# A change to a kernel

A Trainium2 kernel in raw Bass. Each change is traced through the code before it is run; then its result is given, and at the end why.

## The inputs

From the reference program:

~~~python
kernel_name = 'mk_vit_tower_postln_d1_tok_img256_r4_991035'
~~~

The reference program's inputs, by name, type and shape:

~~~text
x: float32 [16, 3, 128, 128]
L0_tok_conv_w: float32 [64, 3, 16, 16]
L0_tok_conv_b: float32 [64]
L0_tok_ln_w: float32 [64]
L0_tok_ln_b: float32 [64]
L0_tok_qkv_w: float32 [192, 64]
L0_tok_qkv_b: float32 [192]
L0_tok_proj_w: float32 [64, 64]
L0_tok_proj_b: float32 [64]
L0_tok_ff_w1: float32 [256, 64]
L0_tok_ff_b1: float32 [256]
L0_tok_ff_w2: float32 [64, 256]
L0_tok_ff_b2: float32 [64]
L0_attn_Wq: float32 [64, 64]
L0_attn_bq: float32 [64]
L0_attn_Wk: float32 [64, 64]
L0_attn_bk: float32 [64]
L0_attn_Wv: float32 [64, 64]
L0_attn_bv: float32 [64]
L0_attn_beta: float32 [2]
L0_ffn_ln1_w: float32 [64]
L0_ffn_ln2_w: float32 [64]
L0_ffn_wq: float32 [64, 64]
L0_ffn_wk: float32 [32, 64]
L0_ffn_wv: float32 [32, 64]
L0_ffn_wo: float32 [64, 64]
L0_ffn_router_w: float32 [8, 64]
L0_ffn_w1: float32 [8, 170, 64]
L0_ffn_w2: float32 [8, 64, 170]
L0_ffn_w3: float32 [8, 170, 64]
~~~

## The kernel

This version passes the check below. Parts that the changes do not touch are left out, as marked.

~~~python
import math
from contextlib import ExitStack
import concourse.bass as bass
from concourse import mybir
ALU = mybir.AluOpType
ACT = mybir.ActivationFunctionType
AX = mybir.AxisListType.X
F32 = mybir.dt.float32
F32R = mybir.dt.float32r
BF16 = mybir.dt.bfloat16
P = 128
B, C, IMG, PATCH = 16, 3, 128, 16
GRID = IMG // PATCH
N = GRID * GRID
D = 64
HALF = 64
COLS = B * N * D // P
HC = COLS // 2
KCH = C * PATCH * PATCH // P
# ... lines 20 to 23 left out
FH, FHD, FKV = 4, 16, 2
NE, HID = 8, 170
REST = HID - P
PER_REST = P // REST
RESTS = -(-NE // PER_REST)
CH = RESTS + NE
UPBUF = 3
def experts_of(chunk):
    if chunk < RESTS:
        return range(chunk * PER_REST, min((chunk + 1) * PER_REST, NE))
    return range(chunk - RESTS, chunk - RESTS + 1)
DOWN_AT = [D * n for n in range(CH + 1)]
EPS = 1e-5
EPS_RMS = 1e-6
XW = 2 * COLS + D
# ... lines 39 to 50 left out
    at = 0
# ... lines 52 to 56 left out
def build(nc, x0, x1, pack_a, pack_b, pack_c, pack_d, pack_e, out):
    with ExitStack() as ctx:
        def sb(name, shape, dt=F32):
            return ctx.enter_context(nc.sbuf_tensor(name, shape, dt))
        made = {}
        def sem(name):
            if name not in made:
                made[name] = ctx.enter_context(nc.semaphore(name))
            return made[name]
        idle_bf = sb("idle_bf", [P, 512], BF16)
        PS = ctx.enter_context(nc.psum_tensor("PS", [P, 8, 512], F32))
# ... lines 68 to 70 left out
        up_w = sb("up_w", [P, 2 * CH * P])
# ... lines 72 to 74 left out
        def a(name):
            return A[:, columns(PACK_A, name)]
        def b(name):
            return Bp[:, columns(PACK_B, name)]
        def c(name):
            return Cp[:, columns(PACK_C, name)]
        shared_x = sb("shared_x", [P, KCH * XW])
        shared_f = sb("shared_f", [P, 4 * COLS])
# ... lines 83 to 85 left out
        kf = sb("kf", [P, COLS])
        emb = kf
        means = sb("means", [P, DOWN_AT[CH] // D])
        squares = sb("squares", [P, COLS])
        normed = sb("normed", [P, COLS])
        sq_sums = sb("sq_sums", [P, 8])
        std = sb("std", [P, 8])
        rstd = sb("rstd", [P, 8])
        std_rms = sb("std_rms", [P, 8])
# ... lines 95 to 98 left out
        pos_b = sb("pos_b", [P, N])
        proj_bias = sb("proj_bias", [P, 1])
        h0 = sb("h0", [P, COLS])
        hidden = shared_f[:, :].rearrange("q (m s c) -> q m s c", m=2, s=2)
        f1 = sb("f1", [P, COLS])
# ... lines 104 to 114 left out
        bias = sb("bias", [P, N])
        q2_bias = sb("q2_bias", [P, 1])
        q2 = qf
        k2 = sb("k2", [P, COLS])
# ... lines 119 to 139 left out
        h45 = attended
# ... lines 141 to 146 left out
        hh = shared_h[:, 0:CH * 2 * COLS].rearrange("q (c s t) -> q c s t", c=CH, s=2)
# ... lines 148 to 150 left out
        few = {k: sb("r_" + k, [P, 8]) for k in
               ("top", "sum", "first_rank", "second", "second_rank", "total", "total_eps", "rtotal")}
        route_parts = sb("route_parts", [P, 4, 4, 2, 2 * NE])
# ... lines 154 to 163 stand in the diff
            n = CONSTS.index(value)
            return consts[:, n:n + 1]
        def tiles(t):
            return t[:, :].rearrange("q (t d) -> q t d", d=D)
        def half(t, g):
            return t[:, g * HC:(g + 1) * HC]
        def vo_part(h2, p, g):
            return vo[HALF * h2:HALF * h2 + HALF, p, 4 * g:4 * g + 4, :, h2, 0:HD]
        def vo3_part(h2, p, g):
            return vo3[HALF * h2:HALF * h2 + HALF, p, 4 * g:4 * g + 4, :, h2, 0:FHD]
        SCORE_BANKS = (6, 2)
# ... lines 175 to 184 stand in the diff
        PARTS_AT = 5
        ROUTE_AT = 6
# ... lines 187 to 189 left out
        FFN1_BANKS = (6, 1)
        block = ctx.enter_context(nc.Block())
        @block.sync
        def _(sp):
            for n in range(KCH // 2):
                sp.dma_start(x0_sb[:, n, :], x0[n]).then_inc(sem(f"x_loaded0_{n}"), 16)
            sp.dma_start(A[:, :], pack_a).then_inc(sem("pack_a_loaded"), 16)
            for n in range(KCH // 2):
                sp.dma_start(x1_sb[:, n, :], x1[n]).then_inc(sem(f"x_loaded1_{n}"), 16)
            sp.dma_start(Bp[:, :], pack_b).then_inc(sem("pack_b_loaded"), 16)
# ... lines 200 to 205 stand in the diff
                sp.dma_start(rows[0][:, 2 * g:2 * g + 2], tiles(out_sb).rearrange("q (u s) d -> q u s d", s=2)[:, 2 * g:2 * g + 2, 0])\
                    .then_inc(sem("stored"), 16)
            sp.wait_ge(sem("stored"), 64)
        @block.tensor
        def _(pe):
            mm, tp = nc.tensor.matmul, nc.tensor.transpose
            ident = a("ident")
# ... lines 213 to 215 left out
            def conv_products(g, n):
                pe.wait_ge(sem(f"x_loaded{g}_{n}"), 16)
                piece = x1_sb if g else x0_sb
                for k in range(2):
                    for s in range(2):
                        m = mm(PS[HALF * s:HALF * s + HALF, 4 + g, 0:HC], x0_sb[:, n, PAIR + k * D:PAIR + (k + 1) * D],
# ... lines 222 to 228 stand in the diff
                    t = mm(PS[:, CENTRED_BANKS[g], (u % 2) * P:(u % 2 + 1) * P], emb[:, u * P:(u + 1) * P], a("centring"),
                           start=True, stop=True)
# ... lines 231 to 252 left out
            def values(src, w, wide, bank, g):
                for u in (2 * g, 2 * g + 1):
                    at = (u % 2) * 2 * wide
                    t = mm(PS[:, bank, at:at + 2 * wide], src[:, u * P:(u + 1) * P], w, start=True, stop=True)
# ... lines 257 to 263 stand in the diff
                values(f1, b("wv"), D, 4 + g, g).then_inc(sem("v1_mm"), 1)
            def scores1(w):
# ... lines 266 to 285 left out
            def mix1(w):
# ... lines 287 to 291 left out
                for s in range(2):
                    r = slice(HALF * s, HALF * s + HALF)
                    for ch in range(4):
                        at = ((w % 4) * 4 + ch) * wide
# ... lines 296 to 299 left out
            def mixed_to_features(name, bank, g):
                pe.wait_ge(sem(name + "_divided"), g + 1)
                for w in range(4 * g, 4 * g + 4):
                    for s in range(2):
                        r = slice(HALF * s, HALF * s + HALF)
                        t = mm(PS[r, bank, (w % 4) * N:(w % 4 + 1) * N], on[r, w, :], ident[r, r], start=True, stop=True)
                t.then_inc(sem(name + "_back"), 1)
            def project1(g):
# ... lines 308 to 314 stand in the diff
            conv_products(0, 1)
            stay_awake(1, 3)
# ... lines 317 to 325 left out
            mm(PS[:, 2, 0:1], b("proj"), b("bv"), start=True, stop=True).then_inc(sem("proj_bv"), 1)
# ... lines 327 to 329 left out
            ffn_down("ffn1", 0, FFN1_BANKS[0])
            stay_awake(1, 3)
# ... lines 332 to 338 stand in the diff
            ffn_down("ffn1", 1, FFN1_BANKS[1])
            scores1(1)
# ... lines 341 to 362 left out
            def turn2(g):
                pe.wait_ge(sem("att2_shifted"), g + 1)
                for u in (2 * g, 2 * g + 1):
                    t = tp(PS[:, 4 * g + 1, (u % 2) * P:(u % 2 + 1) * P], s2_shift[:, u * P:(u + 1) * P], ident)
                t.then_inc(sem("att2_turned"), 1)
            pe.wait_ge(sem("pack_c_loaded"), 16)
            for g in range(2):
                pe.wait_ge(sem("h3_ready"), g + 1)
# ... lines 371 to 377 stand in the diff
                   start=True, stop=True, skip_group_check=True)
                pe.wait_ge(sem("k2_dve"), g + 1)
# ... lines 380 to 390 left out
            def mix2(g):
                pe.wait_ge(sem("v2_ready"), g + 1)
                pe.wait_ge(sem("att2_probs"), g + 1)
                for u in (2 * g, 2 * g + 1):
                    for s in range(2):
                        for p in range(2):
                            r = slice(HALF * p, HALF * p + HALF)
                            at = ((u % 2) * 2 + s) * (D + 1)
# ... lines 399 to 403 left out
            values(h3, c("av"), D, 2, 0).then_inc(sem("v2_mm"), 1)
            turn2(1)
            values(h3, c("av"), D, 6, 1).then_inc(sem("v2_mm"), 1)
# ... lines 407 to 424 left out
            def scores3(g, hg):
# ... lines 426 to 428 left out
                for w in range(4 * g, 4 * g + 4):
                    for s in range(2):
                        rows = slice(HALF * s + 32 * hg, HALF * s + 32 * hg + 32)
# ... lines 432 to 442 left out
            def mix3(i):
# ... lines 444 to 448 left out
                for w in range(4 * g, 4 * g + 4):
                    for s in range(2):
                        r = slice(HALF * s, HALF * s + HALF)
                        at = ((w % 4) * FKV + ch) * wide
# ... lines 453 to 495 left out
            def router_products():
                pe.wait_ge(sem("router_made"), 3)
                for t8 in range(8):
                    u, s = t8 // 2, t8 % 2
                    t = mm(PS[:, LOGITS_BANK, t8 * 2 * NE:(t8 + 1) * 2 * NE], xf[:, u // 2, s, (u % 2) * P:(u % 2 + 1) * P],
# ... lines 501 to 511 stand in the diff
                pe.wait_ge(sem("xf_ready1"), g + 1)
            pe.wait_ge(sem("up_split"), 2)
            half_ready(0)
            for n in range(2 * CH):
# ... lines 516 to 529 left out
                for v in range(2):
                    at = (2 * ch + v) * P
# ... lines 532 to 534 left out
            def expert_down(e, bank, tok):
                pe.wait_ge(sem("hh_ready"), CH + RESTS + e + 1)
                ch = RESTS + e
                for s in range(2):
                    t = mm(PS[HALF * s:HALF * s + HALF, bank, tok], down_w[:, DOWN_AT[ch]:DOWN_AT[ch] + D], hh[:, ch, s, tok],
                           start=True, stop=True)
                t.then_inc(sem("down_mm"), 1)
            def rests_down(g):
                pe.wait_ge(sem("expert_weighted"), 5 + g)
                tok = slice(g * HC, (g + 1) * HC)
                for ch in range(RESTS):
                    for s in range(2):
                        t = mm(PS[HALF * s:HALF * s + HALF, REST_BANKS[g], tok], down_w[:, DOWN_AT[ch]:DOWN_AT[ch] + D], hh[:, ch, s, tok],
# ... lines 548 to 568 stand in the diff
            spread_rests(0, 0)
            spread_rests(1, 1)
            pe.wait_ge(sem("hh_ready"), 2 * CH - 1)
            spread_routes(0)
            spread_routes(1)
            pe.wait_ge(sem("down_centred"), 1)
            every = slice(0, COLS)
# ... lines 576 to 616 stand in the diff
            def bring_table(func):
                f(table_use[:, :], const(1.0), func)
            def roots(name, dst, factor, eps):
# ... lines 620 to 623 left out
            def gelus(name, u_banks, g, between=None):
                act.wait_ge(sem(name + "_up"), g + 1)
                for m in range(2):
                    if m == 1 and between:
                        between()
# ... lines 629 to 641 stand in the diff
            f(std[:, 0:4], sq_sums[:, 0:4], ACT.Sqrt, scale=1.0 / D, bias=const(EPS)).then_inc(sem("ln0_std"), 1)
            bring_table(ACT.Gelu_apprx_tanh)
# ... lines 644 to 650 stand in the diff
                    t = f(q_groups[:, 4 * g:4 * g + 4, h, :], PS[:, QKV_AT[g][0][0], 0:HC].rearrange("q (w n) -> q w n", n=N), ACT.Identity,
                          scale=b("group_mask")[:, h:h + 1], bias=b("bq")[:, h:h + 1])
# ... lines 653 to 657 left out
            def values1(g):
                act.wait_ge(sem("v1_mm"), g + 1)
                src = PS[HALF:P, 4 + g, 0:HC].rearrange("q (t c e d) -> q t c e d", t=4, c=4, e=2)
# ... lines 661 to 665 left out
            act.wait_ge(sem("vo_set"), 3)
            values1(0)
# ... lines 668 to 674 stand in the diff
                if w >= 2:
                    act.wait_ge(sem("att1_mixed"), w - 1)
# ... lines 677 to 683 left out
            for g in range(2):
                act.wait_ge(sem("att1_back"), g + 1)
# ... lines 686 to 692 stand in the diff
                    .then_inc(sem("q2_act"), 1)
            for g in range(2):
# ... lines 695 to 698 left out
            for g in range(2):
                act.wait_ge(sem("ln1_in"), g + 1)
                f(half(squares, g), half(sum2, g), ACT.Square).then_inc(sem("ln1_squared"), 1)
                at = slice(4 * g, 4 * g + 4)
# ... lines 703 to 717 left out
            def values3(g):
                act.wait_ge(sem("v3_mm"), g + 1)
                for h2_ in range(2):
                    for p in range(2):
                        src = PS[HALF * p:HALF * (p + 1), 3 + 4 * g, 0:P].rearrange(
# ... lines 723 to 757 left out
            for n in range(2 * CH):
# ... lines 759 to 761 left out
                f(gate[:, n % UPBUF, :], PS[:, UP_BANKS[n % UPBUF][0], :], ACT.Silu).then_inc(sem("gated"), 1)
# ... lines 763 to 770 left out
                if n == ROUTE_AT + 3:
                    f(small["silu_minus"][:, :, :], small["shift"][:, :, :], ACT.Silu, bias=const(-1.0))\
                        .then_inc(sem("router_silu"), 1)
# ... lines 774 to 789 stand in the diff
                act.wait_ge(sem("out_normed"), g + 1)
                act.dma_start(rows[1][:, 2 * g:2 * g + 2], tiles(out_sb).rearrange("q (u s) d -> q u s d", s=2)[:, 2 * g:2 * g + 2, 1])\
                    .then_inc(sem("stored"), 16)
# ... lines 793 to 802 stand in the diff
            for h2_ in range(2):
                pool.wait_ge(sem("vo_set"), h2_ + 1)
                g_.memset(vo[HALF * h2_:HALF * h2_ + HALF, :, :, :, h2_, HD:HD + 1], 1.0).then_inc(sem("vo_set"), 1)
            pool.wait_ge(sem("vo_set"), 3)
            g_.memset(vo3[:, :, :, :, :, :], 0.0).then_inc(sem("vo_set"), 1)
            for h2_ in range(2):
                pool.wait_ge(sem("vo_set"), h2_ + 4)
# ... lines 810 to 817 stand in the diff
            g_.tensor_scalar(router_s[:, :], c("router"), a("ln2"), None, ALU.mult).then_inc(sem("router_made"), 1)
            pool.wait_ge(sem("router_made"), 1)
            g_.tensor_copy(router_parts[:, 0], router_s[:, :]).then_inc(sem("router_made"), 1)
            pool.wait_ge(sem("router_made"), 2)
            g_.tensor_tensor(router_parts[:, 1], router_s[:, :], router_parts[:, 0].bitcast(F32),
                             ALU.subtract).then_inc(sem("router_made"), 1)
            g_.tensor_copy(causal_bf[:, :].rearrange("q (t n) -> q t n", t=4),
                           c("causal").unsqueeze(1).to_broadcast([P, 4, 2 * N])).then_inc(sem("masks_made"), 1)
            g_.tensor_copy(ident_bf[:, :], a("ident")).then_inc(sem("masks_made"), 1)
            for g in range(2):
                pool.wait_ge(sem("rope_q"), g + 1)
                g_.tensor_tensor(half(q3, g), half(rope[:, 2], g), half(rope[:, 3], g), ALU.add).then_inc(sem("q3_ready"), 1)
# ... lines 830 to 837 stand in the diff
            g_.tensor_copy(pick[:, :, :].rearrange("k e (s d) -> k e s d", d=D),
                           c("pick").rearrange("k (e s) -> k e s", s=2).unsqueeze(3).to_broadcast([P, NE, 2, D]))\
                .then_inc(sem("masks_made"), 1)
            def pair(dst, x0, x1, op):
# ... lines 842 to 844 left out
            routed, helped = sem("router_step"), sem("router_help")
            pool.wait_ge(routed, 1)
            pair("shift", "logits", spread("top"), ALU.subtract).then_inc(sem("logits_read"), 1)
            pool.wait_ge(routed, 3)
            pair("below1", "rank1", spread("first_rank"), ALU.subtract).then_inc(helped, 1)
            pool.wait_ge(sem("router_silu"), 2)
            pool.wait_ge(routed, 4)
            pair("minus_exp", "silu_minus", small["over_plus"][:, :, :], ALU.mult).then_inc(helped, 1)
            pool.wait_ge(routed, 6)
            pair("more", "others", spread("second"), ALU.subtract).then_inc(helped, 1)
            pool.wait_ge(routed, 8)
            pair("below2", "rank2", spread("second_rank"), ALU.subtract).then_inc(helped, 1)
            pool.wait_ge(helped, 4)
            pair("below", "below1", small["below2"][:, :, :], ALU.mult).then_inc(helped, 1)
            pool.wait_ge(routed, 13)
# ... lines 860 to 877 stand in the diff
                block_sums(name, w, n)
# ... lines 879 to 883 left out
            def invert(name, g, dst, src):
                ts = slice(4 * g, 4 * g + 4)
                ve.wait_ge(sem(name + "_std"), g + 1)
                v.reciprocal(dst[:, ts], src[:, ts]).then_inc(sem(name + "_rstd"), 1)
            def scale(name, g, dst, src, by):
                ts = slice(4 * g, 4 * g + 4)
# ... lines 890 to 892 left out
            def normalised0(g):
                ts = slice(4 * g, 4 * g + 4)
                ve.wait_ge(sem("ln0_rstd"), g + 1)
                v.tensor_tensor(tiles(normed)[:, ts], PS[:, CENTRED_BANKS[g], 0:HC].rearrange("q (t d) -> q t d", d=D),
                                rstd[:, ts].unsqueeze(2).to_broadcast([P, 4, D]), ALU.mult).then_inc(sem("ln0_normed"), 1)
            def place0(g):
                ve.wait_ge(sem("emb_turned"), g + 1)
                v.scalar_tensor_tensor(out=half(h0, g).rearrange("q (w n) -> q w n", n=N),
                                       in0=PS[:, 4 + g, 0:HC].rearrange("q (w n) -> q w n", n=N), scalar=a("ln_w"),
                                       in1=pos_b[:, :].unsqueeze(1).to_broadcast([P, W8 // 2, N]),
                                       op0=ALU.mult, op1=ALU.add).then_inc(sem("ffn1_in"), 1)
            def centre_values2():
                centre("av", c("av"), 2).then_inc(sem("v2_centred"), 1)
                ve.wait_ge(sem("v2_centred"), 1)
                centre("abv", c("abv"), 1).then_inc(sem("v2_centred"), 1)
# ... lines 908 to 917 stand in the diff
                if g == 1:
                    ve.wait_ge(sem("v1_mm"), 2)
                v.tensor_scalar(half(kf, g), PS[:, bank, at:at + HC], b("bk"), None, ALU.add).then_inc(sem("kf_ready"), 1)
# ... lines 921 to 926 left out
            def values1(g):
                ve.wait_ge(sem("v1_mm"), g + 1)
                src = PS[0:HALF, 4 + g, 0:HC].rearrange("q (t c e d) -> q t c e d", t=4, c=4, e=2)
# ... lines 930 to 932 left out
            def shift(name, rows, n):
# ... lines 934 to 937 left out
                v.reduce_max(tops, rows, AX).then_inc(sem(name + "_top"), 1)
# ... lines 939 to 942 left out
            def divide(name, bank, g, heads, size):
# ... lines 944 to 948 left out
                v.tensor_tensor(on[:, 4 * g:4 * g + 4, :].rearrange("q w (h d) -> q w h d", h=heads), mix[:, :, :, 0:size],
# ... lines 950 to 967 stand in the diff
            first_slots1(0, range(3))
# ... lines 969 to 985 left out
                    divide("att1", 4, 0, HEADS, HD)
# ... lines 987 to 993 stand in the diff
                v.scalar_tensor_tensor(out=half(h2, g), in0=PS[:, 2 + g, 0:HC], scalar=proj_bias[:, 0:1],
                                       in1=half(h0, g), op0=ALU.add, op1=ALU.add).then_inc(sem("ffn2_in"), 1)
                up = slice(g * CH * P, (g + 1) * CH * P)
                v.scalar_tensor_tensor(out=up_lo[:, up], in0=up_w[:, up], scalar=a("ln2"), in1=up_hi[:, up].bitcast(F32),
                                       op0=ALU.mult, op1=ALU.subtract).then_inc(sem("up_split"), 1)
# ... lines 999 to 1001 left out
            for g in range(2):
                ve.wait_ge(sem("ffn2_down"), g + 1)
                v.scalar_tensor_tensor(out=half(h3, g), in0=PS[:, 6 + g, 0:HC], scalar=b("ff2_b"),
                                       in1=half(h2, g), op0=ALU.add, op1=ALU.add).then_inc(sem("h3_ready"), 1)
# ... lines 1006 to 1008 left out
            for g in range(2):
                ts = slice(4 * g, 4 * g + 4)
                rows = PS[:, 4 * g, 0:HC].rearrange("q (w n) -> q w n", n=N)
# ... lines 1012 to 1019 left out
                                c("abv").unsqueeze(1).to_broadcast([P, 4, D]), ALU.add).then_inc(sem("v2_ready"), 1)
            less_means("down", down_w[:, :], DOWN_AT[CH] // D).then_inc(sem("down_centred"), 1)
            def divide2(g):
                ts = slice(4 * g, 4 * g + 4)
# ... lines 1024 to 1065 left out
            def normalised(g):
                ts = slice(4 * g, 4 * g + 4)
# ... lines 1068 to 1070 left out
            def low_part(g):
                ts = slice(4 * g, 4 * g + 4)
# ... lines 1073 to 1096 left out
            routes = route_parts[:, :, 2, :]
            routed = sem("router_step")
            helped = sem("router_help")
# ... lines 1100 to 1103 left out
            for n in range(2 * CH):
# ... lines 1105 to 1147 left out
                if n == ROUTE_AT + 9:
                    ve.wait_ge(helped, 5)
                    v.scalar_tensor_tensor(out=small["chosen"][:, :, :], in0=small["below"][:, :, :], scalar=0.0,
                                           in1=small["minus_exp"][:, :, :], op0=ALU.is_equal, op1=ALU.mult).then_inc(routed, 1)
                    ve.wait_ge(routed, 10)
                    sum_of("total", "chosen").then_inc(routed, 1)
                if n == ROUTE_AT + 10:
                    ve.wait_ge(routed, 11)
                    v.scalar_tensor_tensor(out=few["total_eps"][:, :], in0=few["sum"][:, :], scalar=1e-9, in1=few["total"][:, :],
                                           op0=ALU.mult, op1=ALU.add).then_inc(routed, 1)
                    ve.wait_ge(routed, 12)
                    v.reciprocal(few["rtotal"][:, :], few["total_eps"][:, :]).then_inc(routed, 1)
# ... lines 1160 to 1172 stand in the diff
                v.tensor_tensor(hh[0:used, t // 2, t % 2, :], PS[0:used, REST_SPREAD_BANKS[t], :], hh[0:used, t // 2, t % 2, :], ALU.mult)\
# ... lines 1174 to 1210 stand in the diff
        return np.asarray(t[name])
    def both(m):
# ... lines 1213 to 1227 left out
    pos = np.arange(N, dtype=np.float32)[:, None]
# ... lines 1229 to 1233 left out
    pack_a = pack(PACK_A, dict(
        ident=np.eye(P, dtype=np.float32), conv_b=col(w("L0_tok_conv_b")),
# ... lines 1236 to 1276 left out
    down = np.zeros((P, DOWN_AT[CH]), np.float32)
    w2 = w("L0_ffn_w2").transpose(0, 2, 1)
    for ch in range(CH):
        for n, ex in enumerate(experts_of(ch)):
            rows, part = (slice(n * REST, (n + 1) * REST), slice(P, HID)) if ch < RESTS else (slice(0, P), slice(0, P))
# ... lines 1282 to 1301 left out
~~~

## The check

Each version is built for the chip and then run in the instruction-level simulator with its race detector on. The run must end, and the outputs must be finite and agree with the reference within bounds. A version can fail by a data race, a semaphore race, a deadlock, NaN or inf, wrong values, a read of memory that it has not written, or a refusal by the build. The simulator fills memory that was never written with NaN and refuses most reads of bytes that still belong to an earlier tile.

## Change 1, to the kernel above

~~~diff
--- before.py
+++ after.py
@@ -154,10 +154,14 @@
         route_rows = sb("route_rows", [P, COLS], F32R)
         pick = sb("pick", [P, NE, P], F32R)
         pick_rest = sb("pick_rest", [P, 2 * RESTS, PER_REST * REST], F32R)
-        spread_w = up_w[:, 0:4 * COLS].rearrange("q (k c) -> q k c", k=4)
+        route_exact = sb("route_exact", [P, COLS])
+        rest_spread = (shared_f[:, UPBUF * COLS:(UPBUF + 1) * COLS], shared_x[:, (NE + 3) * COLS:(NE + 4) * COLS])
+        def spread_of(e):
+            return up_w[:, e * COLS:(e + 1) * COLS] if e < 5 else shared_x[:, (NE + e - 5) * COLS:(NE + e - 4) * COLS]
         product = shared_x[:, 0:NE * COLS].rearrange("q (e c) -> q e c", e=NE)
         summed = s2
-        total6 = k2
+        total = k2
+        h6 = kf
         out_sb = normed
         CONSTS = (1.0, EPS, EPS_RMS, EPS_RMS * EPS, -1.0)
         def const(value):
@@ -175,10 +179,11 @@
         TURNED_BANKS = ((1, 4), (3, 7))
         UP_BANKS = ((2, 6), (1, 3), (0, 5))
         DOWN_BANKS = (4, 7, 1, 3, 4, 7, 1, 3)
-        REST_SPREAD_BANKS = (1, 3, 2, 6, 2, 6)
+        REST_SPREAD_BANKS = (1, 3, 2, 6)
+        EXACT_AT = 6 * 2 * NE
         LOGITS_BANK = 4
         ROUTED_BANK = 7
-        SPREAD_BANKS = (0, 5, 0, 5, 2, 6, 2, 6)
+        SPREAD_BANKS = (0, 5)
         FINAL_BANKS = (0, 5)
         REST_BANKS = (4, 7)
         HIGH_AFTER = 1
@@ -200,6 +205,22 @@
             sp.dma_start(up_w[:, :], pack_d).then_inc(sem("up_w_loaded"), 16)
             sp.dma_start(Cp[:, :], pack_c).then_inc(sem("pack_c_loaded"), 16)
             sp.dma_start(down_w[:, :], pack_e).then_inc(sem("down_w_loaded"), 16)
+            sp.wait_ge(sem("exact_made"), 1)
+            def send_route(s, e, dst, name):
+                line = EXACT_AT + s * NE + e
+                sp.dma_start(dst, route_exact[line:line + 1, :].unsqueeze(1).to_broadcast([1, dst.shape[0], COLS])).then_inc(sem(name), 16)
+            def send_expert(e):
+                for s in range(2):
+                    send_route(s, e, spread_of(e)[HALF * s:HALF * s + HALF], f"route_sent{min(e, 4 + e // 6 * 2)}")
+            def send_rests(t):
+                for n, e in enumerate(experts_of(t // 2)):
+                    send_route(t % 2, e, rest_spread[t - 4][n * REST:(n + 1) * REST], "rests_sent")
+            send_expert(2)
+            send_expert(3)
+            send_rests(4)
+            send_rests(5)
+            for e in range(4, NE):
+                send_expert(e)
             rows = out.rearrange("(s u p) n d -> s (p n) u d", s=2, p=2)
             for g in range(2):
                 sp.wait_ge(sem("out_normed"), g + 1)
@@ -222,7 +243,7 @@
                                piece[:, n, (2 * k + s) * HC:(2 * k + s + 1) * HC],
                                start=(n == 0 and k == 0), stop=(n == KCH // 2 - 1 and k == 1))
                 if n == KCH // 2 - 1:
-                    m.then_inc(sem(f"conv_summed{g}"), 1)
+                    m.then_inc(sem("conv_summed"), 1)
             def centre_embedding(g):
                 pe.wait_ge(sem(f"emb_ready{g}"), 1)
                 for u in (2 * g, 2 * g + 1):
@@ -257,7 +278,7 @@
                 return t
             def queries_keys1(g):
                 (q_bank, q_at), (k_bank, k_at), _ = QKV_AT[g]
-                pe.wait_ge(sem(f"f1_ready{g}"), 1)
+                pe.wait_ge(sem("f1_ready"), g + 1)
                 mm(PS[:, q_bank, q_at:q_at + HC], b("wq"), half(f1, g), start=True, stop=True).then_inc(sem("q1_mm"), 1)
                 mm(PS[:, k_bank, k_at:k_at + HC], b("wk"), half(f1, g), start=True, stop=True).then_inc(sem("k1_mm"), 1)
             def values1(g):
@@ -308,7 +329,7 @@
                 pe.wait_ge(sem("att1_ready"), g + 1)
                 mm(PS[:, 2 + g, 0:HC], b("proj"), half(attended, g),
                    start=True, stop=True).then_inc(sem("proj_mm"), 1)
-            pe.wait_ge(sem("idle_made"), 1)
+            pe.wait_ge(sem("set_up"), 1)
             stay_awake(7, 3)
             conv_products(0, 0)
             stay_awake(1, 3)
@@ -332,7 +353,7 @@
             queries_keys1(0)
             turn_embedding(1)
             values1(0)
-            pe.wait_ge(sem("proj_bias_made"), 1)
+            pe.wait_ge(sem("biases_made"), 2)
             ffn_up("ffn1", h0, (0, 2), 1)
             pe.wait_ge(sem("vo_set"), 3)
             scores1(0)
@@ -371,7 +392,7 @@
                 cols = slice(g * HC, (g + 1) * HC)
                 mm(PS[:, 4 * g, 0:HC], c("aq"), h3[:, cols], start=True, stop=True).then_inc(sem("q2_mm"), 1)
                 mm(PS[:, 4 * g + 1, 0:HC], c("ak"), h3[:, cols], start=True, stop=True).then_inc(sem("k2_mm"), 1)
-            pe.wait_ge(sem("bias_made"), 2)
+            pe.wait_ge(sem("biases_made"), 4)
             for g in range(2):
                 pe.wait_ge(sem("q2_act"), g + 1)
                 mm(PS[:, 4 * g, 0:HC].rearrange("q (w n) -> q w n", n=N), ident, bias[:, :].unsqueeze(1).to_broadcast([P, 4, N]),
@@ -501,11 +522,9 @@
                            router_parts[:, :, :].rearrange("q l e -> q (l e)"), start=True, stop=True)
                 t.then_inc(sem("logits_mm"), 1)
             def routes_to_rows():
-                pe.wait_ge(sem("route_split"), 1)
+                pe.wait_ge(sem("route_split"), 2)
                 for u in range(4):
-                    t = mm(PS[:, ROUTED_BANK, u * P:(u + 1) * P],
-                           route_parts[:, u].rearrange("q c l k -> q (c l k)"), ident,
-                           start=True, stop=True)
+                    t = tp(PS[:, ROUTED_BANK, u * P:(u + 1) * P], route_parts[:, u].rearrange("q c l k -> q (c l k)"), ident)
                 t.then_inc(sem("routes_turned"), 1)
             def half_ready(g):
                 pe.wait_ge(sem("xf_ready0"), g + 1)
@@ -548,21 +567,18 @@
                                start=(ch == 0), stop=(ch == RESTS - 1))
                 t.then_inc(sem("rest_mm"), 1)
             def spread_routes(e):
-                rows = slice(4 * NE * (e % 4), 4 * NE * (e % 4 + 1))
+                rows = slice(4 * NE * (e % 3), 4 * NE * (e % 3 + 1))
                 mm(PS[:, SPREAD_BANKS[e], :], pick[rows, e, :], route_rows[rows, :], start=True, stop=True)\
                     .then_inc(sem("routes_spread"), 1)
             def spread_rests(t, group):
                 rows = slice(4 * NE * group, 4 * NE * (group + 1))
                 mm(PS[0:PER_REST * REST, REST_SPREAD_BANKS[t], :], pick_rest[rows, t, :], route_rows[rows, :], start=True, stop=True)\
                     .then_inc(sem("rests_spread"), 1)
-            def open_final(g):
-                pe.wait_ge(sem("h45_centred"), g + 1)
-                mm(PS[:, FINAL_BANKS[g], 0:HC], ident, half(h45, g), start=True, stop=True, skip_group_check=True)
-            def turn_into_final(src, g):
+            def turn_total(g):
+                pe.wait_ge(sem("total_ready"), g + 1)
                 for u in (2 * g, 2 * g + 1):
-                    t = mm(PS[:, FINAL_BANKS[g], (u % 2) * P:(u % 2 + 1) * P], src[:, u * P:(u + 1) * P], ident,
-                           start=False, stop=True, skip_group_check=True)
-                return t
+                    t = tp(PS[:, FINAL_BANKS[g], (u % 2) * P:(u % 2 + 1) * P], total[:, u * P:(u + 1) * P], ident)
+                t.then_inc(sem("total_turned"), 1)
             pe.wait_ge(sem("route_rows_made"), 1)
             pe.wait_ge(sem("masks_made"), 3)
             pe.wait_ge(sem("hh_ready"), 2 * CH - 2)
@@ -576,41 +592,21 @@
             expert_down(0, DOWN_BANKS[0], every)
             pe.wait_ge(sem("hh_ready"), 2 * CH)
             spread_rests(2, 2)
-            spread_rests(3, 3)
+            spread_rests(3, 0)
             expert_down(1, DOWN_BANKS[1], every)
             pe.wait_ge(sem("rest_weighted"), 1)
             expert_down(2, DOWN_BANKS[2], every)
-            pe.wait_ge(sem("routes_out"), 2)
-            spread_routes(2)
-            spread_routes(3)
+            pe.wait_ge(sem("rest_weighted"), 2)
+            expert_down(3, DOWN_BANKS[3], every)
+            for e in range(4, NE):
+                pe.wait_ge(sem("expert_weighted"), e - 3)
+                expert_down(e, DOWN_BANKS[e], every)
             pe.wait_ge(sem("rest_weighted"), 4)
-            spread_rests(4, 0)
-            spread_rests(5, 1)
-            expert_down(3, DOWN_BANKS[3], every)
-            pe.wait_ge(sem("expert_weighted"), 1)
-            expert_down(4, DOWN_BANKS[4], every)
-            pe.wait_ge(sem("rest_weighted"), 6)
-            spread_routes(4)
-            spread_routes(5)
-            pe.wait_ge(sem("expert_weighted"), 2)
-            expert_down(5, DOWN_BANKS[5], every)
-            pe.wait_ge(sem("routes_out"), 4)
-            open_final(0)
-            open_final(1)
-            pe.wait_ge(sem("routes_out"), 6)
-            spread_routes(6)
-            spread_routes(7)
-            pe.wait_ge(sem("expert_weighted"), 3)
-            expert_down(6, DOWN_BANKS[6], every)
+            pe.wait_ge(sem("last_rests"), 2)
             rests_down(0)
             rests_down(1)
-            pe.wait_ge(sem("expert_weighted"), 4)
-            expert_down(7, DOWN_BANKS[7], every)
-            for g in range(2):
-                pe.wait_ge(sem("total6_ready"), g + 1)
-                turn_into_final(total6, g)
-                pe.wait_ge(sem("last_weighted"), g + 1)
-                turn_into_final(product[:, NE - 1], g).then_inc(sem("h6_ready"), 1)
+            turn_total(0)
+            turn_total(1)
         @block.scalar
         def _(act):
             f = nc.scalar.activation
@@ -629,13 +625,13 @@
                     f(hidden[:, m, :, g * HC:(g + 1) * HC],
                       PS[:, u_banks[g]:u_banks[g] + 2, m * HC:(m + 1) * HC],
                       ACT.Gelu_apprx_tanh, bias=b("ff1_b")[:, m:m + 1]).then_inc(sem(name + "_gelu"), 1)
-            act.wait_ge(sem("consts_made"), 1)
+            act.wait_ge(sem("set_up"), 2)
             bring_table(ACT.Sqrt)
             def squares0(g):
                 act.wait_ge(sem("emb_centred"), g + 1)
                 f(half(squares, g), PS[:, CENTRED_BANKS[g], 0:HC], ACT.Square).then_inc(sem("ln0_squared"), 1)
             act.wait_ge(sem("pack_a_loaded"), 16)
-            act.wait_ge(sem("conv_summed0"), 1)
+            act.wait_ge(sem("conv_summed"), 1)
             f(half(emb, 0), PS[:, 4, 0:HC], ACT.Identity, bias=a("conv_b")).then_inc(sem("emb_ready0"), 1)
             squares0(0)
             act.wait_ge(sem("ln0_sq_sum"), 1)
@@ -644,7 +640,7 @@
             act.wait_ge(sem("pack_b_loaded"), 16)
             gelus("ffn1", (0, 2), 0, lambda: squares0(1))
             act.wait_ge(sem("ffn1_down"), 1)
-            f(half(f1, 0), PS[:, FFN1_BANKS[0], 0:HC], ACT.Identity, bias=b("ff2_b")).then_inc(sem("f1_ready0"), 1)
+            f(half(f1, 0), PS[:, FFN1_BANKS[0], 0:HC], ACT.Identity, bias=b("ff2_b")).then_inc(sem("f1_ready"), 1)
             def queries1(g):
                 act.wait_ge(sem("q1_mm"), g + 1)
                 for h in range(2):
@@ -668,7 +664,7 @@
             gelus("ffn1", (0, 2), 1)
             bring_table(ACT.Exp)
             act.wait_ge(sem("ffn1_down"), 2)
-            f(half(f1, 1), PS[:, FFN1_BANKS[1], 0:HC], ACT.Identity, bias=b("ff2_b")).then_inc(sem("f1_ready1"), 1)
+            f(half(f1, 1), PS[:, FFN1_BANKS[1], 0:HC], ACT.Identity, bias=b("ff2_b")).then_inc(sem("f1_ready"), 1)
             scale1 = float(HD) ** -0.5
             for w in range(W8):
                 act.wait_ge(sem("att1_turned"), w + 1)
@@ -686,7 +682,7 @@
                 f(half(attended, g), PS[:, g, 0:HC], ACT.Copy).then_inc(sem("att1_ready"), 1)
             for g in range(2):
                 gelus("ffn2", (4, 0), g)
-            act.wait_ge(sem("bias_made"), 2)
+            act.wait_ge(sem("biases_made"), 4)
             for g in range(2):
                 act.wait_ge(sem("q2_mm"), g + 1)
                 f(half(q2, g), PS[:, 4 * g, 0:HC], ACT.Identity, scale=float(D) ** -0.5, bias=q2_bias[:, :])\
@@ -774,16 +770,15 @@
                 if n == ROUTE_TURN - 1:
                     act.wait_ge(sem("routes_turned"), 1)
                     f(route_rows[:, :], PS[:, ROUTED_BANK, :], ACT.Copy).then_inc(sem("route_rows_made"), 1)
-            for e in range(NE):
+            f(route_exact[EXACT_AT:EXACT_AT + 2 * NE, :], PS[EXACT_AT:EXACT_AT + 2 * NE, ROUTED_BANK, :], ACT.Copy).then_inc(sem("exact_made"), 1)
+            for e in range(2):
                 act.wait_ge(sem("routes_spread"), e + 1)
-                if e >= 4:
-                    act.wait_ge(sem("expert_weighted"), e - 3)
-                f(spread_w[:, e % 4, :], PS[:, SPREAD_BANKS[e], :], ACT.Copy).then_inc(sem("routes_out"), 1)
+                f(spread_of(e), PS[:, SPREAD_BANKS[e], :], ACT.Copy).then_inc(sem("routes_out"), 1)
             for g in range(2):
                 if g == 0:
                     bring_table(ACT.Sqrt)
                 act.wait_ge(sem("h6_ready"), g + 1)
-                f(half(squares, g), PS[:, FINAL_BANKS[g], 0:HC], ACT.Square).then_inc(sem("lnf_squared"), 1)
+                f(half(squares, g), half(h6, g), ACT.Square).then_inc(sem("lnf_squared"), 1)
             roots("lnf", std, 1.0 / D, EPS)
             rows = out.rearrange("(s u p) n d -> s (p n) u d", s=2, p=2)
             for g in range(2):
@@ -793,10 +788,10 @@
         @block.gpsimd
         def _(pool):
             g_ = nc.gpsimd
-            g_.memset(idle_bf[:, :], 0.0).then_inc(sem("idle_made"), 1)
+            g_.memset(idle_bf[:, :], 0.0).then_inc(sem("set_up"), 1)
             for n, value in enumerate(CONSTS):
                 t = g_.memset(consts[:, n:n + 1], value)
-            t.then_inc(sem("consts_made"), 1)
+            t.then_inc(sem("set_up"), 1)
             g_.memset(minus_half[:, :], -0.5)
             g_.memset(v2[:, :, D:D + 1], 1.0)
             g_.memset(vo[:, :, :, :, :, :], 0.0).then_inc(sem("vo_set"), 1)
@@ -810,8 +805,8 @@
                 g_.memset(vo3[HALF * h2_:HALF * h2_ + HALF, :, :, :, h2_, FHD:FHD + 1], 1.0).then_inc(sem("vo_set"), 1)
             pool.wait_ge(sem("vo_set"), 6)
             pool.wait_ge(sem("ln0_sq_sum"), 2)
-            g_.tensor_scalar(std[:, 4:8], sq_sums[:, 4:8], 1.0 / D, EPS, ALU.mult, ALU.add).then_inc(sem("ln0_above"), 1)
-            pool.wait_ge(sem("ln0_above"), 1)
+            g_.tensor_scalar(std[:, 4:8], sq_sums[:, 4:8], 1.0 / D, EPS, ALU.mult, ALU.add).then_inc(sem("variance"), 1)
+            pool.wait_ge(sem("variance"), 1)
             g_.tensor_tensor(rstd[:, 4:8], std[:, 4:8], minus_half[:, 4:8], ALU.pow).then_inc(sem("ln0_rstd"), 1)
             pool.wait_ge(sem("pack_a_loaded"), 16)
             pool.wait_ge(sem("pack_c_loaded"), 16)
@@ -830,8 +825,8 @@
             for g in range(2):
                 at = slice(4 * g, 4 * g + 4)
                 pool.wait_ge(sem("rms2_sq_sum"), g + 1)
-                g_.tensor_scalar(std_rms[:, at], sq_sums[:, at], EPS_RMS, None, ALU.add).then_inc(sem("rms2_above"), 1)
-                pool.wait_ge(sem("rms2_above"), g + 1)
+                g_.tensor_scalar(std_rms[:, at], sq_sums[:, at], EPS_RMS, None, ALU.add).then_inc(sem("variance"), 1)
+                pool.wait_ge(sem("variance"), 2 + g)
                 g_.tensor_tensor(rstd_rms[:, at], std_rms[:, at], minus_half[:, at], ALU.pow).then_inc(sem("rms2_rstd"), 1)
             g_.tensor_copy(pick_rest[:, :, :].rearrange("k t (n j) -> k (t n) j", n=PER_REST),
                            c("pick_rest").unsqueeze(2).to_broadcast([P, 2 * RESTS * PER_REST, REST]))
@@ -860,18 +855,35 @@
             pair("weights", "chosen", spread("rtotal"), ALU.mult).then_inc(helped, 1)
             routes = small["weights"][:, :, :].rearrange("q (u s) e -> q u (s e)", s=2)
             pool.wait_ge(helped, 6)
-            four = routes.unsqueeze(2).to_broadcast([P, 4, 4, 2 * NE])
-            g_.tensor_copy(route_parts[:, :, :, 0, :].bitcast(F32R), four).then_inc(helped, 1)
+            three = routes.unsqueeze(2).to_broadcast([P, 4, 3, 2 * NE])
+            g_.tensor_copy(route_parts[:, :, 0:3, 0, :].bitcast(F32R), three).then_inc(helped, 1)
+            g_.tensor_copy(route_parts[:, :, 3, :, :], routes.unsqueeze(2).to_broadcast([P, 4, 2, 2 * NE])).then_inc(sem("route_split"), 1)
             pool.wait_ge(helped, 7)
-            g_.tensor_tensor(route_parts[:, :, :, 1, :], four, route_parts[:, :, :, 0, :], ALU.subtract).then_inc(sem("route_split"), 1)
+            g_.tensor_tensor(route_parts[:, :, 0:3, 1, :], three, route_parts[:, :, 0:3, 0, :], ALU.subtract).then_inc(sem("route_split"), 1)
+            for t in (4, 5):
+                used = REST * len(experts_of(t // 2))
+                pool.wait_ge(sem("rests_sent"), 16 * len(experts_of(t // 2)))
+                g_.tensor_tensor(hh[0:used, t // 2, t % 2, :], hh[0:used, t // 2, t % 2, :], rest_spread[t - 4][0:used], ALU.mult)\
+                    .then_inc(sem("last_rests"), 1)
+            def sum_pair(dst, other):
+                g_.tensor_tensor(product[:, dst], product[:, dst], product[:, other], ALU.add).then_inc(sem("pairs_summed"), 1)
+            pool.wait_ge(sem("expert_weighted"), 2)
+            sum_pair(0, 1)
+            pool.wait_ge(sem("expert_weighted"), 4)
+            sum_pair(2, 3)
+            pool.wait_ge(sem("pairs_summed"), 2)
+            sum_pair(0, 2)
+            pool.wait_ge(sem("pairs_summed"), 3)
+            pool.wait_ge(sem("experts_summed"), 1)
+            sum_pair(0, 4)
         @block.vector
         def _(ve):
             v = nc.vector
             def block_sums(name, w, n):
-                v.reduce_sum(means[:, 0:n], w.rearrange("q (n d) -> q n d", d=D), AX).then_inc(sem(name + "_sum"), 1)
+                v.reduce_sum(means[:, 0:n], w.rearrange("q (n d) -> q n d", d=D), AX).then_inc(sem("block_sums"), 1)
             def less_means(name, w, n):
                 blocks = w.rearrange("q (n d) -> q n d", d=D)
-                ve.wait_ge(sem(name + "_sum"), 1)
+                ve.wait_ge(sem("block_sums"), 1 + ("av", "abv", "down").index(name))
                 return v.scalar_tensor_tensor(out=blocks, in0=means[:, 0:n].unsqueeze(2).to_broadcast([P, n, D]),
                                               scalar=-1.0 / D, in1=blocks, op0=ALU.mult, op1=ALU.add)
             def centre(name, w, n):
@@ -908,10 +920,10 @@
             def make_bias():
                 v.tensor_scalar(q2_bias[:, :], c("abq"), float(D) ** -0.5, None, ALU.mult)
                 v.tensor_scalar(bias[:, :], c("cosines")[:, N:2 * N], c("beta")[:, 1:2], None, ALU.mult)\
-                    .then_inc(sem("bias_made"), 1)
-                ve.wait_ge(sem("bias_made"), 1)
+                    .then_inc(sem("biases_made"), 1)
+                ve.wait_ge(sem("biases_made"), 3)
                 v.scalar_tensor_tensor(out=bias[:, :], in0=c("cosines")[:, 0:N], scalar=c("beta")[:, 0:1], in1=bias[:, :],
-                                       op0=ALU.mult, op1=ALU.add).then_inc(sem("bias_made"), 1)
+                                       op0=ALU.mult, op1=ALU.add).then_inc(sem("biases_made"), 1)
             def keys1(g):
                 ve.wait_ge(sem("k1_mm"), g + 1)
                 bank, at = QKV_AT[g][1]
@@ -950,18 +962,18 @@
                                 rec.unsqueeze(3).to_broadcast([P, 4, heads, size]), ALU.mult)\
                     .then_inc(sem(name + "_divided"), 1)
             ve.wait_ge(sem("pack_a_loaded"), 16)
-            v.tensor_scalar(pos_b[:, :], a("pos"), a("ln_b"), None, ALU.add).then_inc(sem("pos_b_made"), 1)
+            v.tensor_scalar(pos_b[:, :], a("pos"), a("ln_b"), None, ALU.add).then_inc(sem("biases_made"), 1)
             sum_squares("ln0", 0)
             invert("ln0", 0, rstd, std)
             normalised0(0)
-            ve.wait_ge(sem("pos_b_made"), 1)
+            ve.wait_ge(sem("biases_made"), 1)
             place0(0)
-            ve.wait_ge(sem("conv_summed1"), 1)
+            ve.wait_ge(sem("conv_summed"), 2)
             v.tensor_scalar(half(emb, 1), PS[:, 5, 0:HC], a("conv_b"), None, ALU.add).then_inc(sem("emb_ready1"), 1)
             sum_squares("ln0", 1)
             ve.wait_ge(sem("pack_b_loaded"), 16)
             ve.wait_ge(sem("proj_bv"), 1)
-            v.tensor_tensor(proj_bias[:, :], PS[:, 2, 0:1], b("bp"), ALU.add).then_inc(sem("proj_bias_made"), 1)
+            v.tensor_tensor(proj_bias[:, :], PS[:, 2, 0:1], b("bp"), ALU.add).then_inc(sem("biases_made"), 1)
             normalised0(1)
             keys1(0)
             place0(1)
@@ -987,7 +999,7 @@
             ve.wait_ge(sem("up_w_loaded"), 16)
             v.tensor_scalar(up_hi[:, :], up_w[:, :], a("ln2"), None, ALU.mult).then_inc(sem("up_high"), 1)
             divide("att1", 5, 1, HEADS, HD)
-            ve.wait_ge(sem("proj_bias_made"), 1)
+            ve.wait_ge(sem("biases_made"), 2)
             ve.wait_ge(sem("up_high"), 1)
             for g in range(2):
                 ve.wait_ge(sem("proj_mm"), g + 1)
@@ -1160,13 +1172,13 @@
                 if n in (ROUTE_AT + 11, ROUTE_AT + 12):
                     g = n - ROUTE_AT - 11
                     ts = slice(4 * g, 4 * g + 4)
-                    v.reduce_sum(means[:, ts], tiles(h45)[:, ts], AX).then_inc(sem("h45_sum"), 1)
+                    v.reduce_sum(means[:, ts], tiles(h45)[:, ts], AX).then_inc(sem("h45_step"), 1)
                 if n in (ROUTE_AT + 13, ROUTE_AT + 14):
                     g = n - ROUTE_AT - 13
                     ts = slice(4 * g, 4 * g + 4)
-                    ve.wait_ge(sem("h45_sum"), g + 1)
+                    ve.wait_ge(sem("h45_step"), g + 1)
                     v.scalar_tensor_tensor(out=tiles(h45)[:, ts], in0=means[:, ts].unsqueeze(2).to_broadcast([P, 4, D]),
-                                           scalar=-1.0 / D, in1=tiles(h45)[:, ts], op0=ALU.mult, op1=ALU.add).then_inc(sem("h45_centred"), 1)
+                                           scalar=-1.0 / D, in1=tiles(h45)[:, ts], op0=ALU.mult, op1=ALU.add).then_inc(sem("h45_step"), 1)
             def weight_rest(t):
                 used = REST * len(experts_of(t // 2))
                 ve.wait_ge(sem("rests_spread"), t + 1)
@@ -1174,37 +1186,42 @@
                     .then_inc(sem("rest_weighted"), 1)
             for t in range(4):
                 weight_rest(t)
-            for e in range(NE - 1):
+            for e in range(NE):
                 ve.wait_ge(sem("down_mm"), e + 1)
-                ve.wait_ge(sem("routes_out"), e + 1)
-                v.tensor_tensor(product[:, e], PS[:, DOWN_BANKS[e], :], spread_w[:, e % 4], ALU.mult)\
+                if e < 2:
+                    ve.wait_ge(sem("routes_out"), e + 1)
+                else:
+                    ve.wait_ge(sem(f"route_sent{min(e, 4 + e // 6 * 2)}"), 32 if e < 4 else 64)
+                v.tensor_tensor(product[:, e], PS[:, DOWN_BANKS[e], :], spread_of(e), ALU.mult)\
                     .then_inc(sem("expert_weighted"), 1)
-                if e:
-                    ve.wait_ge(sem("expert_weighted"), e + 1)
-                    if e > 1:
-                        ve.wait_ge(sem("experts_summed"), e - 1)
-                    v.tensor_tensor(summed[:, :], product[:, 0] if e == 1 else summed[:, :], product[:, e], ALU.add)\
-                        .then_inc(sem("experts_summed"), 1)
-                if e == 1:
-                    weight_rest(4)
-                    weight_rest(5)
-            ve.wait_ge(sem("experts_summed"), NE - 2)
-            for g in range(2):
+                if e == 5:
+                    ve.wait_ge(sem("expert_weighted"), 6)
+                    v.tensor_tensor(product[:, 4], product[:, 4], product[:, 5], ALU.add).then_inc(sem("experts_summed"), 1)
+            ve.wait_ge(sem("expert_weighted"), NE)
+            v.tensor_tensor(summed[:, :], product[:, 6], product[:, 7], ALU.add).then_inc(sem("experts_summed"), 1)
+            ve.wait_ge(sem("experts_summed"), 2)
+            ve.wait_ge(sem("pairs_summed"), 4)
+            v.tensor_tensor(summed[:, :], summed[:, :], product[:, 0], ALU.add).then_inc(sem("experts_summed"), 1)
+            ve.wait_ge(sem("experts_summed"), 3)
+            def total_of(g):
                 ve.wait_ge(sem("rest_mm"), g + 1)
-                v.tensor_tensor(half(total6, g), half(PS[:, REST_BANKS[g], :], g), half(summed, g), ALU.add)\
-                    .then_inc(sem("total6_ready"), 1)
-            ve.wait_ge(sem("down_mm"), NE)
-            ve.wait_ge(sem("routes_out"), NE)
-            for g in range(2):
-                v.tensor_tensor(half(product[:, NE - 1], g), half(PS[:, DOWN_BANKS[NE - 1], :], g), half(spread_w[:, (NE - 1) % 4], g), ALU.mult)\
-                    .then_inc(sem("last_weighted"), 1)
+                v.tensor_tensor(half(total, g), half(PS[:, REST_BANKS[g], :], g), half(summed, g), ALU.add)\
+                    .then_inc(sem("total_ready"), 1)
+            def residual_of(g):
+                ve.wait_ge(sem("total_turned"), g + 1)
+                ve.wait_ge(sem("h45_step"), g + 3)
+                v.tensor_tensor(half(h6, g), PS[:, FINAL_BANKS[g], 0:HC], half(h45, g), ALU.add).then_inc(sem("h6_ready"), 1)
+            total_of(0)
+            total_of(1)
+            residual_of(0)
+            residual_of(1)
             for g in range(2):
                 sum_squares("lnf", g)
             for g in range(2):
                 invert("lnf", g, rstd, std)
                 ts = slice(4 * g, 4 * g + 4)
                 ve.wait_ge(sem("lnf_rstd"), g + 1)
-                v.tensor_tensor(tiles(out_sb)[:, ts], PS[:, FINAL_BANKS[g], 0:HC].rearrange("q (t d) -> q t d", d=D),
+                v.tensor_tensor(tiles(out_sb)[:, ts], tiles(h6)[:, ts],
                                 rstd[:, ts].unsqueeze(2).to_broadcast([P, 4, D]), ALU.mult).then_inc(sem("out_normed"), 1)
 def layouts(np, t):
     def w(name):
~~~

### Trace

1. The diff, hunk by hunk.
 - Buffers: `route_exact` [128,512] is added. `rest_spread` and `spread_of` alias `up_w`, `shared_x` and `shared_f`. `total` is `k2` and `h6` is `kf`.
 - Banks: `REST_SPREAD_BANKS` has 4 entries, `SPREAD_BANKS` is (0, 5), and `EXACT_AT` is 96.
 - Sync: row broadcasts by DMA, with semaphores `route_sent2/3/4/6` and `rests_sent`.
 - Merged semaphores: `conv_summed`, `f1_ready`, `set_up`, `biases_made`, `variance`, `block_sums`, `h45_step`.
 - Tensor: `routes_to_rows` uses `tp` and waits for `route_split` 2. Row groups are e % 3. The expert_down sequence is new, and `turn_total` replaces the final accumulation.
 - Scalar: an exact copy out of bank 7, two spread copies, and a Square on `h6`.
 - Pool: the split into three parts plus an exact part, weighting of rests 4 and 5, and `sum_pair`.
 - Vector: all eight products, sums, totals and the residual.

2. Constants. REST = 42 and PER_REST = 3, so RESTS = 3, CH = 11 and 2*CH = 22. COLS = 16*64*64/128 = 512. XW = 1088, so `shared_x` holds 6*1088 = 6528 columns. `spread_of(7)` is columns 5120 to 5632 and `rest_spread[1]` is 5632 to 6144, both inside. `spread_of(4)` ends at 2560 of the 2816 columns in `up_w`. Bounds hold.

3. Can a merged semaphore be met by a wrong increment? `conv_summed` is incremented by tensor only, group 0 then group 1. `set_up` comes from pool only, idle first. `f1_ready` comes from scalar only. `variance` reaches 1, then 2 and 3, with waits at 1 and 2+g. `biases_made` comes from vector: pos_b 1, proj_bias 2, make_bias 3 and 4; the call of `make_bias` is left out, so its place is not judged. `h45_step` receives sums at n = 17 and 18 under numbers 1 and 2, then centrings at n = 19 and 20 under 3 and 4; `g + 3` fits, with ROUTE_AT = 6. These close on single incrementing engines.

4. Row layout. `"q c l k -> q (c l k)"` puts part 3 on rows 96 to 127, and rows 96 to 111 hold l = 0. `line = EXACT_AT + s * NE + e` runs from 96 to 111, which matches `(s e)`. The copy `route_exact[96:112]` reads PSUM at partitions 96 to 111, a quadrant start. Products by `pick` now use rows 0 to 95 only, where the hi/lo split lives. `routes_to_rows` waits for `route_split` 2, reached by the exact copy and the subtract on pool; the F32R copy comes before them through `helped` 7. Values look right.

5. Sources of the DMAs. Each is one partition with a repeated middle dimension; the Trainium skill's DMA page allows a source to repeat, and dim 0 is still the partition. Destinations name each element once. `sp.wait_ge(sem("exact_made"), 1)` orders the read of `route_exact`.

6. Names and counts. `min(e, 4 + e // 6 * 2)` gives 2, 3, 4, 4, 6, 6 for e = 2 to 7. Two DMAs on names 2 and 3 give 32; four on names 4 and 6 give 64. Vector waits for 32 when e < 4 and for 64 otherwise, always the full total. This closes.

7. `rests_sent`. `send_rests(4)` and `send_rests(5)` each loop over `experts_of(2)` = range(6, 8), two DMAs each, four in all, ending at 64. Pool waits `16 * len(experts_of(t // 2))` = 32 at t = 4 and again 32 at t = 5. At t = 5 nothing asks for 64, so `rest_spread[1][0:used]` can be read before DMAs three and four land. At t = 4 the count 32 can also be made up of parts of all four transfers: the skill's DMA page says that DMAs in flight sharing one semaphore can fill each other's count. No other wait on pool between the two trips covers the second pair. This is a fault: unordered read against DMA write, and also an ambiguous wait.

8. Bank 7. Scalar now reads the turned routes in it twice: `f(route_rows[:, :], PS[:, ROUTED_BANK, :], ACT.Copy)` inside the loop, and, after the loop, `PS[EXACT_AT:EXACT_AT + 2 * NE, ROUTED_BANK, :]` with `exact_made`. The next writer of bank 7 is `expert_down(1, DOWN_BANKS[1], every)`, DOWN_BANKS[1] = 7, on tensor; its second half writes partitions 64 to 127, which include 96 to 111. Does tensor wait for the second read? Its waits from there on are `route_rows_made` 1, `masks_made` 3, `hh_ready` 20 and 21, `down_centred` 1, `hh_ready` 22, and inside expert_down(1) `hh_ready` 11+3+1+1 = 16. `exact_made` is awaited only by sync.

9. Could `hh_ready` 22 imply the exact copy? It follows the last `gated` increment, which scalar issues at n = 21, before the exact copy in its program. The gated increment fires on that Silu's completion; the 512-column exact copy can then still be running while the last hh is made and tensor goes on. Some scalar lines in the loop are left out, but all precede the exact copy, so none can carry its completion. The next link, `rest_weighted` 1, comes after expert_down(1). Nothing orders write against read. The PSUM page also makes tensor write against scalar read in one bank and quadrant a collision.

10. Other banks. expert_down(2) writes bank 1 after `rest_weighted` 1, (3) writes bank 3 after 2. expert_down(4) to (7) write banks 4, 7, 1, 3 after `expert_weighted` 1 to 4. `rests_down` writes banks 4 and 7 after `expert_weighted` 5 and 6. Banks 0 and 5 are rewritten by `turn_total` only after `total_ready`, behind vector's `routes_out` waits. These close.

11. Sums. Pool makes 0+1, 2+3, then 0+2 after `pairs_summed` 2, then 0+4 after 3 and `experts_summed` 1. Vector sums 6+7, waits for `pairs_summed` 4, and adds. `rests_down` waits for `last_rests` 2. No cycle: DMAs need only `exact_made`, which needs only scalar's loop.

12. Weighing. Two faults stand. The bank 7 one comes first in time: tensor's write of expert 1 is close to the exact copy, while `rests_sent` is waited for only after the DMAs that follow that copy. It is unordered on every schedule. The `rests_sent` fault would give a semaphore race or another data race later. The forecast is a data race, on bank 7 first.

Verdict before the run: it fails with a data race (chance of passing: 4 in 100).

### Result

The version failed with a data race.

~~~text
PsumBankConflict: PSUM bank conflict (core 0): PE WRITE(PS) and the earlier Activation READ(PS) both use PSUM bank 7, partitions 96-127, and nothing orders them: the earlier instruction is Activation instruction #102 and engine PE is only synchronized with Activation instructions through #101.
Prior Instruction I-1016 : ACT Activation out=[dt.float32@route_exact_set+49152:[[512, 16], [1, 512]]] in=[dt.float32@PS_set+396800:[[4096, 16], [1, 512]], 0, 1, 0] func=ActivationFunctionType.Copy  update:S[exact_made]++1
Current Instruction I-755 :  PE Matmult out=[dt.float32@PS_set+265728:[[4096, 64], [1, 512]]] in=[dt.float32@shared_h_set+4608:[[11264, 128], [1, 512]], dt.float32@down_w_set+256:[[704, 128], [1, 64]]] start_tensor_calc=True stop_tensor_calc=True tile_size=(128, 64) tile_position=(0, 64)  update:S[down_mm]++1
~~~

## Trying a fix

Steps 8 and 9 found it: I-755 is the upper half of `expert_down(1, DOWN_BANKS[1], every)`, I-1016 the exact copy from bank 7, Activation #102. Tensor must await `exact_made`. Step 7's `rests_sent` fault is mended too: both trips must require all four DMAs, 64.

~~~diff
--- before.py
+++ after.py
@@ -594,4 +594,5 @@
             spread_rests(2, 2)
             spread_rests(3, 0)
+            pe.wait_ge(sem("exact_made"), 1)
             expert_down(1, DOWN_BANKS[1], every)
             pe.wait_ge(sem("rest_weighted"), 1)
@@ -863,5 +864,5 @@
             for t in (4, 5):
                 used = REST * len(experts_of(t // 2))
-                pool.wait_ge(sem("rests_sent"), 16 * len(experts_of(t // 2)))
+                pool.wait_ge(sem("rests_sent"), 32 * len(experts_of(t // 2)))
                 g_.tensor_tensor(hh[0:used, t // 2, t % 2, :], hh[0:used, t // 2, t % 2, :], rest_spread[t - 4][0:used], ALU.mult)\
                     .then_inc(sem("last_rests"), 1)
~~~

Tensor now starts expert 1 only after the copy's own completion, and `exact_made` needs nothing from that matmul, so no cycle arises. The count 64 covers every `rests_sent` increment and adds no semaphore. The remaining risk is that the new DMA destinations in `shared_x` and `shared_f` overlap left-out buffers whose readers are not ordered before `exact_made`. Passing is likely. Chance of passing: 77 in 100.

The patched version passed the check.

The run confirms that the check accepts both added orders; it tests neither hunk alone, and the patched version was not run on a chip. The patch cures the bank 7 fault and keeps the change. "both trips must require all four DMAs, 64" holds only while they share `rests_sent`. With one semaphore per trip, 32 each would do, and the weighting at t = 4 would not wait for `send_rests(5)`, an overlap given up here.

## Why change 1 failed

The deciding rule is in the Trainium skill's PSUM page: accesses by two engines to one bank and 32-partition quadrant must be ordered. Before the change, `pe.wait_ge(sem("route_rows_made"), 1)` covered the last printed scalar read of bank 7. A chip could be harmed too (not run): by that page an overlap raises an error and mostly corrupts the read, and a late read would send expert results instead of routes.

The trace in hindsight. The forecast was right. Step 8 decided it. Its list of tensor's waits omits `hh_ready` 15 in `expert_down(0, ...)`, which changes nothing.

Step 4 is false in "the F32R copy comes before them through `helped` 7": only the subtract follows that wait; the exact copy is issued before it. Tensor's `route_split` 2 still covers all three.

Step 9 leans on left-out lines for how `hh_ready` follows `gated`; the message's #101 settles that no wait reached the copy.

Step 7's second fault stands in the failing version's code: nothing there waits for the full count of 64. The failing run did not report it, and no run showed it alone. The patched version does not have it, since both trips wait for 64.

To carry over. When a change adds a later read of a PSUM bank by one engine, find the next access by another engine to that bank and quadrant, and check that it is ordered after the new read's completion. A wait that reaches only the earlier read is not enough.
